# A change to a kernel

A Trainium2 kernel in raw Bass. Each change is traced through the code before it is run; then its result is given, and at the end why.

## The inputs

From the reference program:

~~~python
kernel_name = 'mk_gnn_preln_d2_gnn_r64_c79a39'
~~~

The reference program's inputs, by name, type and shape:

~~~text
x: float32 [100000, 128]
src: int32 [25000]
dst: int32 [25000]
edge_attr_128: float32 [25000, 128]
edge_attr_32: float32 [25000, 32]
edge_weight: float32 [25000]
L0_gnn_Wk: float32 [128, 128]
L0_gnn_Wq: float32 [128, 128]
L0_gnn_Wv: float32 [128, 128]
L0_gnn_W_dis: float32 [1, 8]
L0_gnn_W_beta: float32 [384, 1]
L0_gnn_ln1_g: float32 [128]
L0_gnn_ln1_b: float32 [128]
L0_gnn_W_ff1: float32 [128, 256]
L0_gnn_W_ff2: float32 [256, 128]
L1_gnn_w_in: float32 [128, 64]
L1_gnn_b_in: float32 [64]
L1_gnn_w_f1: float32 [32, 64]
L1_gnn_b_f1: float32 [64]
L1_gnn_w_f2: float32 [64, 64]
L1_gnn_b_f2: float32 [64]
L1_gnn_w_o1: float32 [64, 128]
L1_gnn_b_o1: float32 [128]
L1_gnn_w_o2: float32 [128, 128]
L1_gnn_b_o2: float32 [128]
~~~

## The kernel

This version passes the check below. Parts that the changes do not touch are left out, as marked.

~~~python
import concourse.bass as bass
from concourse import mybir
from contextlib import ExitStack
F32 = mybir.dt.float32
I32 = mybir.dt.int32
ALU = mybir.AluOpType
ACT = mybir.ActivationFunctionType
P = 128
T = 4
R = P * T
U = 4
EPS = 1e-5
# ... lines 13 to 16 left out
class At:
# ... lines 18 to 20 left out
    def slot(self, n, back=0):
        return (self.m - back) % n
    def done(self, back=0):
        return self.ones(self.m - back + 1)
    def landed(self, back=0, parts=1):
        return self.sixteens((self.m - back) // self.slots + 1, parts)
    def count(self, per, j, back=0):
        return self.rounds * (self.per_round * per) + ((self.m - back) * per + j)
    def row(self, eng, per):
        if isinstance(self.rounds, int):
            return self.m * per
        return eng.snap(self.rounds * (self.per_round * per) + self.m * per)
    def row_back(self, eng, groups, per):
        if isinstance(self.rounds, int):
            return (groups - 1 - self.m) * per
        return eng.snap((groups - 1 - self.m) * per - self.rounds * (self.per_round * per))
def walk(eng, ticks, pieces, parts=(1,), a_round=U, depth=5):
    last = max(lag for _, lag, _ in pieces)
# ... lines 39 to 51 left out
    with eng.Fori(first, rounds) as q:
        counts = {}
        for kind in dict.fromkeys(kind for kind, _, _ in pieces):
# ... lines 55 to 57 left out
            ones = {c: eng.snap(q * per + c) for c in range(low, per + 2)}
            sixteens = {(c, n): eng.snap(q * (16 * n * turns) + 16 * n * c)
# ... lines 60 to 69 left out
EACH = Groups(1, U)
SPARSE = Groups(4, 2)
ROUND = 8
def after(eng, sem, value):
    if not isinstance(value, int) or value > 0:
        eng.wait_ge(sem, value)
def held(eng, passed, sem, value):
    if not isinstance(value, int):
        eng.wait_ge(sem, value)
        eng.sem_inc(passed, 1)
    elif value > 0:
        eng.wait_ge(sem, value)
def build(nc, x, attrT, fT, w_col, w_row, src_col, dst_col, next_col, src_row, dst_row,
          Wk, Wq, Wv, W_dis, W_beta, ln1_g, ln1_b, W_ff1, W_ff2,
          w_in, b_in, w_f1, b_f1, w_f2, b_f2, w_o1, b_o1, w_o2, b_o2, out):
    N, D = x.shape
    HEADS = W_dis.shape[1]
    F = W_ff1.shape[1]
    H2 = F // P
# ... lines 89 to 91 left out
    assert GROUPS == SPARSE.every * EG
# ... lines 93 to 100 left out
    with ctx:
        def sb(name, shape, dt=F32):
            return ctx.enter_context(nc.sbuf_tensor(name, shape, dt))
# ... lines 104 to 107 left out
        def sems(*names):
            return [sem(n) for n in names]
        bank = ctx.enter_context(nc.psum_tensor("bank", [P, 8, R], F32))
        class Stats:
            def __init__(self, name, n, sb):
                self.n = n
                self.bn = sb(name + "_bn", [P, 2, n, 6])
                self.dif = sb(name + "_dif", [P, 2, n])
                self.spread = sb(name + "_spread", [P, 2, n])
                self.sq = sb(name + "_sq", [P, 2, n])
                self.mean = sb(name + "_mean", [P, 2, n])
# ... lines 119 to 141 stand in the diff
                   .then_inc(self.roots, 1)
# ... lines 143 to 160 stand in the diff
        z_bias = sb("z_bias", [P, H2])
        eps_col = sb("eps_col", [P, 1])
        half_col = sb("half_col", [P, 1])
        tiny_col = sb("tiny_col", [HEADS, 1])
        wb_x = sb("wb_x", [P, D])
        wb_d = sb("wb_d", [P, D])
# ... lines 167 to 189 left out
        consts_loaded, made, sp_passed, pool_passed, pe_passed, made_too, c_dve, c_act, c_pe, zeroed, agg_zero = sems(
            "consts_loaded", "made", "sp_passed", "pool_passed", "pe_passed", "made_too", "c_dve", "c_act", "c_pe", "zeroed", "agg_zero")
# ... lines 192 to 206 left out
        def named(prefix, words):
            return sems(*(f"{prefix}_{w}" for w in words.split()))
# ... lines 209 to 211 left out
        def fsb(name, shape, dt=F32):
            sizes = dict(zip("abc", shape[1:]))
            width = 1
            for n in sizes.values():
                width *= n
            part = room[0:shape[0], taken[0]:taken[0] + width]
            taken[0] += width
            assert taken[0] <= ROOM, name
            part = part if dt == F32 else part.bitcast(dt)
            names = " ".join(sizes)
            return part.rearrange(f"p ({names}) -> p {names}", **sizes) if len(sizes) > 1 else part
# ... lines 223 to 246 left out
        f_st = Stats("f_st", 2 * T, fsb)
        f_loaded, f_got, f_xd_out, f_q_out = (ring(n, 2) for n in ("f_loaded", "f_got", "f_xd_out", "f_q_out"))
        (f_xn_done, f_tr_done, f_h_done, f_kqv_done, f_kv_done, f_flags_done, f_prod_done, f_l_done, f_pen_done,
         f_carry_done, f_max_done, f_was_done, f_args_done, f_exps_done, f_den_done, f_lden_done, f_rden_done,
         f_rlast_done, f_spread_done, f_ev_done, f_sum_done, f_q_done) = named("f", (
             "xn_done tr_done h_done kqv_done kv_done flags_done prod_done l_done pen_done carry_done max_done was_done "
             "args_done exps_done den_done lden_done rden_done rlast_done spread_done ev_done sum_done q_done"))
        TR_S = K_ = A_ = 4
        TR_D = Q_ = E_ = 5
        V_ = R_ = 6
        L_ = 7
        d_x = fsb("d_x", [P, U, T, D])
        d_xc = fsb("d_xc", [P, U, T, D])
        d_out = fsb("d_out", [P, 2, T, D])
        d_u = fsb("d_u", [P, U, T, D])
        d_un = fsb("d_un", [P, 2, T, D])
        d_unT = fsb("d_unT", [P, R])
        d_rz = fsb("d_rz", [P, H2, R])
# ... lines 265 to 279 stand in the diff
                eng.wait_ge(landed, 16 * parts * ((count - 1 - k) // len(ring) + 1))
        def nxt(eng, sem, a, groups):
            if isinstance(a.rounds, int) and a.m == groups - 1:
                eng.wait_ge(sem, a.done())
            else:
                eng.wait_ge(sem, a.done(-1))
        def first_of(a):
            return isinstance(a.rounds, int) and a.m == 0
        def nodes_stored(eng):
            all_of(eng, f_q_out, EG)
            all_of(eng, f_xd_out, EG)
            all_of(eng, d_stored, GROUPS)
        def edges_over(eng):
            for done in (b_totc_done, b_out_done, b_idx_done):
                eng.wait_ge(done, EG)
        def node_rows(dram, at):
            at = min(at, N - R) if isinstance(at, int) else at
            return dram[bass.ds(at, R), :].rearrange("(p j) d -> p j d", j=T)
        def spill(dram, at):
            return dram[bass.ds(at, P), :].rearrange("p (j d) -> p j d", j=T)
        def col_of(dram, at):
            return dram[bass.ds(at, P), :]
        def tiles(b):
            return bank[:, b].rearrange("p (j d) -> p j d", j=T)
# ... lines 304 to 309 left out
        c_b = c_row[:].rearrange("p (a d) -> p a d", a=1).to_broadcast([P, T, D])
        with nc.Block() as block:
            @block.sync
            def _(sp):
                for dst, src in LOADS:
                    sp.dma_start(dst, src).then_inc(consts_loaded, 16)
# ... lines 316 to 322 left out
                def f_load(a):
                    k = a.slot(2)
                    at_p, at_r = a.row(sp, P), a.row(sp, R)
                    held(sp, sp_passed, f_l_done, a.done(2))
# ... lines 327 to 331 left out
                def f_spill_rows(a):
                    at_p = a.row(sp, P)
                    held(sp, sp_passed, f_got[a.slot(2)], a.landed(0, 2 * T))
                    sp.dma_start(spill(xd_dram, at_p), f_x[:, a.slot(2), T:]).then_inc(f_xd_out[a.slot(2)], 16)
                def f_spill_q(a):
                    at_r = a.row(sp, R)
                    held(sp, sp_passed, f_q_done, a.done())
                    sp.dma_start(q_dram[:, bass.ds(at_r, R)], f_q[:, a.slot(2)]).then_inc(f_q_out[a.slot(2)], 16)
                def d_load(a):
                    k, at = a.slot(U), a.row(sp, R)
                    held(sp, sp_passed, d_u_done, a.done(U))
                    held(sp, sp_passed, d_xc_done, a.done(U))
                    sp.dma_start(d_x[:, k], node_rows(x, at)).then_inc(d_loaded[k], 16)
                def d_store(a):
                    k, at = a.slot(U), a.row(sp, R)
                    held(sp, sp_passed, d_out_done, a.done())
                    if isinstance(at, int) and at > N - R:
                        held(sp, sp_passed, d_stored[a.slot(U, 1)], a.landed(1))
                    sp.dma_start(node_rows(out, at), d_out[:, a.slot(2)]).then_inc(d_stored[k], 16)
                walk(sp, GROUPS, [(SPARSE, 3, f_load), (EACH, 0, d_load), (SPARSE, 9, f_spill_rows), (SPARSE, 18, f_spill_q),
                                  (EACH, 9, d_store)], (1, 2 * T), ROUND)
                nodes_stored(sp)
            @block.gpsimd
# ... lines 355 to 360 stand in the diff
                pool.iota(trash_i[:], pattern=[[P, T]], base=TRASH, channel_multiplier=1).then_inc(made, 1)
                pool.wait_ge(zeroed, 1)
                pool.affine_select(out=ident[:], in_=ident[:], compare_op=ALU.not_equal, fill=1.0, base=0,
                                   pattern=[[-1, P]], channel_multiplier=1).then_inc(made, 1)
                pool.affine_select(out=upper[:], in_=upper[:], compare_op=ALU.is_gt, fill=0.0, base=0,
# ... lines 366 to 378 left out
                def f_gathers(tiles_of_rows):
                    def step(a):
                        k = a.slot(2)
                        if tiles_of_rows[0] == 0:
                            held(pool, pool_passed, f_loaded[k], a.landed(0, 5))
                            held(pool, pool_passed, f_xn_done, a.done(2))
                            held(pool, pool_passed, f_xd_out[k], a.landed(2))
                        for i in tiles_of_rows:
                            gather(pool, f_x[:, k, i], x, f_idx[:, k, i // T, i % T:i % T + 1], N - 1, f_got[k])
                    return step
                def d_base(a):
# ... lines 390 to 395 stand in the diff
                    held(pool, pool_passed, d_stored[a.slot(U, 2)], a.landed(2))
# ... lines 397 to 403 stand in the diff
                dve.memset(tiny_col[:], 1e-16)
                dve.memset(ones_col[:], 1.0)
                dve.memset(half_col[:], 0.5).then_inc(c_dve, 1)
                dve.wait_ge(consts_loaded, ALL_LOADED)
                dve.tensor_scalar(w1_g[:], w1_raw[:], g_col[:, 0:1], None, ALU.mult)
                dve.tensor_tensor(wb_he_col[:], wb_he[:, 0:1], wb_he[:, 1:2], ALU.add)
                dve.tensor_tensor(wb_row[:], wb_x[:], wb_d[:], ALU.subtract).then_inc(c_dve, 1)
                dve.wait_ge(c_act, 3)
                dve.scalar_tensor_tensor(ssp_b[:], b_o1_col[:], 0.0, ssp_ln[:], ALU.max, ALU.add).then_inc(c_dve, 1)
                dve.wait_ge(c_dve, 3)
# ... lines 414 to 419 stand in the diff
                    f_st.on_vector(dve, a, f_x[:, a.slot(2)])
                def f_normed(a):
                    s = a.slot(2)
                    f_st.wait_rstd(dve, a)
                    after(dve, f_tr_done, a.done(1))
                    for j in range(2 * T):
                        last = dve.tensor_scalar(f_xn[:, j], f_x[:, s, j], f_st.mean[:, s, j:j + 1],
                                                 f_st.rstd[:, s, j:j + 1], ALU.subtract, ALU.mult)
                    last.then_inc(f_xn_done, 1)
                def f_flags(a):
                    s = k = a.slot(2)
                    dve.wait_ge(f_loaded[k], a.landed(0, 5))
# ... lines 432 to 441 left out
                    dve.tensor_scalar(f_pen[:], f_same[:], 1.0, FAR, ALU.subtract, ALU.mult).then_inc(f_pen_done, 1)
                def f_products(a):
                    dve.wait_ge(f_kv_done, a.done())
                    after(dve, f_l_done, a.done(1))
                    dve.tensor_tensor(f_prod[:], f_kT[:], bank[:, Q_], ALU.mult).then_inc(f_prod_done, 1)
                def f_maxima(a):
# ... lines 448 to 451 left out
                    dve.tensor_tensor_scan(f_max[:, s, 1:R + 1], f_pen[:], bank[0:HEADS, L_], f_max[:, s, 0:1], ALU.add,
                                           ALU.max).then_inc(f_max_done, 1)
                    dve.tensor_tensor(f_was[:, 0:1], f_max[:, s, 0:1], f_pen[:, 0:1], ALU.add)
                    dve.wait_ge(f_max_done, a.done())
                    dve.tensor_tensor(f_was[:, 1:R], f_max[:, s, 1:R], f_pen[:, 1:R], ALU.add).then_inc(f_was_done, 1)
                    after(dve, f_exps_done, a.done(1))
                    dve.tensor_tensor(f_arg[:, 1], bank[0:HEADS, L_], f_max[:, s, 1:R + 1], ALU.subtract)
                    dve.wait_ge(f_was_done, a.done())
                    dve.tensor_tensor(f_arg[:, 0], f_was[:], f_max[:, s, 1:R + 1], ALU.subtract).then_inc(f_args_done, 1)
                def f_denominators(a):
                    s = a.slot(2)
                    dve.wait_ge(f_exps_done, a.done())
                    dve.tensor_tensor_scan(f_den[:, s], f_ae[:, 0], f_ae[:, 1], 0.0 if first_of(a) else f_den[:, 1 - s, R - 1:R],
                                           ALU.mult, ALU.add).then_inc(f_den_done, 1)
                def f_divisors(a):
                    dve.wait_ge(f_rden_done, a.done())
                    after(dve, f_spread_done, a.done(1))
                    dve.tensor_tensor(f_rlast[:], f_rden[:], f_last[:], ALU.mult).then_inc(f_rlast_done, 1)
                def f_sums(a):
# ... lines 471 to 473 left out
                    dve.tensor_tensor(f_ev[:], f_vT[:, s], bank[:, E_], ALU.mult).then_inc(f_ev_done, 1)
                    dve.wait_ge(f_ev_done, a.done())
                    after(dve, f_q_done, a.done(2))
                    dve.tensor_tensor_scan(f_sum[:, s], bank[:, A_], f_ev[:], 0.0 if first_of(a) else f_sum[:, 1 - s, R - 1:R],
                                           ALU.mult, ALU.add).then_inc(f_sum_done, 1)
                    dve.wait_ge(f_sum_done, a.done())
                    after(dve, f_q_out[s], a.landed(2))
                    dve.tensor_tensor(f_q[:, s], f_sum[:, s], bank[:, R_], ALU.mult).then_inc(f_q_done, 1)
                def d_stats(a):
                    dve.wait_ge(d_loaded[a.slot(U)], a.landed())
                    d_xst.on_vector(dve, a, d_x[:, a.slot(U)])
                def d_centred(a):
                    s, k = a.slot(2), a.slot(U)
                    d_xst.wait_mean(dve, a)
                    after(dve, d_y_done, a.done(U))
                    for j in range(T):
# ... lines 490 to 496 stand in the diff
                    for j in range(T):
                        last = dve.scalar_tensor_tensor(d_junk[:, j], d_u[:, k, j], 1.0, wb_row[:], ALU.mult, ALU.mult,
                                                        accum_out=d_dot[:, s, j:j + 1])
                    last.then_inc(d_dot_done, 1)
                def d_logits(a):
                    s = a.slot(2)
                    dve.wait_ge(d_dot_done, a.done())
                    d_xst.wait_rstd(dve, a)
                    dve.tensor_tensor(d_arg[:, s], d_dot[:, s], d_xst.rstd[:, s], ALU.mult).then_inc(d_arg_done, 1)
                def d_gates(a):
                    s = a.slot(2)
                    dve.wait_ge(d_ex_done, a.done())
                    dve.tensor_scalar(d_exp1[:, s], d_ex[:, s], 1.0, None, ALU.add).then_inc(d_exp1_done, 1)
                    dve.wait_ge(d_exp1_done, a.done())
                    dve.reciprocal(d_beta[:, s], d_exp1[:, s]).then_inc(d_beta_done, 1)
                    dve.wait_ge(d_beta_done, a.done())
                    dve.tensor_tensor(d_scale[:, s], d_beta[:, s], d_xst.rstd[:, s], ALU.mult).then_inc(d_scale_done, 1)
# ... lines 514 to 546 stand in the diff
                                   (SPARSE, 13, f_sums), (SPARSE, 11, f_divisors), (SPARSE, 7, f_flags), (SPARSE, 9, f_maxima),
                                   (SPARSE, 10, f_denominators)], (1, 5, 2 * T), ROUND)
            @block.scalar
            def _(act):
                act.preload_act_table_set("natural_log_exp_and_others")
                act.wait_ge(consts_loaded, ALL_LOADED)
# ... lines 553 to 555 left out
                act.activation(ssp_exp[:], ssp_abs[:], ACT.Exp, scale=-1.0).then_inc(c_act, 1)
                act.wait_ge(c_act, 2)
                act.activation(ssp_ln[:], ssp_exp[:], ACT.Ln, scale=0.5, bias=half_col[:, 0:1]).then_inc(c_act, 1)
                act.wait_ge(c_dve, 5)
                def f_roots(a):
                    f_st.wait_mean(act, a)
                    f_st.on_scalar(act, a)
# ... lines 563 to 572 left out
                def f_exps(a):
                    act.wait_ge(f_args_done, a.done())
                    after(act, f_spread_done, a.done(1))
                    act.activation(f_ae[:], f_arg[:], ACT.Exp).then_inc(f_exps_done, 1)
                def f_reciprocals(a):
                    act.wait_ge(f_den_done, a.done())
                    act.activation(f_lden[:], f_den[:, a.slot(2)], ACT.Ln, bias=tiny_col[:, 0:1]).then_inc(f_lden_done, 1)
                    act.wait_ge(f_lden_done, a.done())
                    after(act, f_rlast_done, a.done(1))
                    act.activation(f_rden[:], f_lden[:], ACT.Exp, scale=-1.0).then_inc(f_rden_done, 1)
                def d_exps(a):
                    s = a.slot(2)
                    act.wait_ge(d_arg_done, a.done())
                    act.activation(d_ex[:, s], d_arg[:, s], ACT.Exp, scale=-1.0).then_inc(d_ex_done, 1)
                def d_roots(a):
                    d_xst.wait_mean(act, a)
                    d_xst.on_scalar(act, a)
                def d_roots_of_w(a):
                    act.wait_ge(d_uvar_done, a.done())
                    d_ust.on_scalar(act, a, d_uvar)
                def d_transposed(a):
                    act.wait_ge(d_tr_done, a.done())
                    act.activation(d_unT[:], bank[:, D_TR], ACT.Copy).then_inc(d_unT_done, 1)
                def d_hidden(a):
                    act.wait_ge(d_z_done, a.done())
                    after(act, d_o_done, a.done(1))
                    for h in range(H2):
# ... lines 600 to 614 stand in the diff
                                   (EACH, 4, d_last_norm), (EACH, 1, d_transposed), (SPARSE, 6, f_relus),
                                   (SPARSE, 7, f_keys)], (1,), ROUND)
            @block.tensor
            def _(pe):
                pe.wait_ge(consts_loaded, ALL_LOADED)
                pe.wait_ge(c_dve, 4)
# ... lines 621 to 626 stand in the diff
                    pe.wait_ge(f_xn_done, a.done())
                    after(pe, f_q_done, a.done(2))
                    for e, to in enumerate((TR_S, TR_D)):
                        for j in range(T):
                            last = pe.transpose(bank[:, to, j * P:(j + 1) * P], f_xn[:, e * T + j], ident[:])
                    last.then_inc(f_tr_done, 1)
                def f_products(a):
                    k = a.slot(2)
                    pe.wait_ge(f_loaded[k], a.landed(0, 5))
# ... lines 636 to 651 left out
                def d_transposes(a):
                    s = a.slot(2)
                    pe.wait_ge(d_un_done, a.done())
                    after(pe, d_unT_done, a.done(1))
                    for j in range(T):
                        last = pe.transpose(bank[:, D_TR, j * P:(j + 1) * P], d_un[:, s, j], ident[:])
                    last.then_inc(d_tr_done, 1)
                def d_up(a):
# ... lines 660 to 666 stand in the diff
                    after(pe, d_y_done, a.done(1))
                    for j in range(T):
                        for h in range(H2):
                            last = pe.matmul(tiles(D_O)[:, j], d_rz[:, h, j * P:(j + 1) * P], w2_sb[:, h],
                                             start=(h == 0), stop=(h == H2 - 1))
                    last.then_inc(d_o_done, 1)
                walk(pe, GROUPS, [(EACH, 2, d_down), (SPARSE, 12, f_spreads), (EACH, 1, d_transposes), (SPARSE, 6, f_transposes),
                                  (EACH, 1, d_up), (SPARSE, 6, f_products), (SPARSE, 8, f_logits)], (1, 5), ROUND)
# ... lines 675 to 678 left out
        sp_passed, pool_passed, pe_passed = sems("sp_passed_too", "pool_passed_too", "pe_passed_too")
# ... lines 680 to 715 left out
        (b_dot, b_arg0, b_arg, b_ex, b_exp1, b_beta, b_nbeta, b_scale, b_nm, b_flag, b_away, b_jump) = (
            fsb("b_" + n, [P, T]) for n in "dot arg0 arg ex exp1 beta nbeta scale nm flag away jump".split())
        b_xst, b_wst, b_yst, b_zst = (Stats(n, T, fsb) for n in ("b_xst", "b_wst", "b_yst", "b_zst"))
        b_loaded, b_put, b_added, b_lead_out = ring("b_loaded"), ring("b_put"), ring("b_added"), ring("b_lead_out")
        (b_next_done, b_g_done, b_tr_done, b_u_done, b_dot_done, b_arg0_done, b_arg_done, b_ex_done, b_exp1_done,
# ... lines 721 to 724 left out
         b_jump_done, b_idx_done, b_more_done, b_out_idx_done) = named("b", (
             "next_done g_done tr_done u_done dot_done arg0_done arg_done ex_done exp1_done beta_done nbeta_done "
             "a_done w_done un_done utr_done unT_done z_done rz_done o_done y_done nm_done yn_done x1_done "
             "out_done u1_done u1tr_done u1T_done hh_done fl_done abs_done exp_done ln_done pos_done ssp_done w2_done "
# ... lines 729 to 746 left out
        (c_tr_done, c_aT_done, c_z_done, c_abs_done, c_exp_done, c_ln_done, c_pos_done, c_ssp_done, c_o_done,
         c_res_done) = named("c", "tr_done aT_done z_done abs_done exp_done ln_done pos_done ssp_done o_done res_done")
        C_TR, C_Z, C_O = 0, 1, 2
        with nc.Block() as block:
            @block.sync
            def _(sp):
                def b_load(a):
                    k = a.slot(U)
                    at_p, at_r = a.row_back(sp, EG, P), a.row_back(sp, EG, R)
                    held(sp, sp_passed, b_xij_done, a.done(U))
# ... lines 757 to 765 left out
                def b_spill_lead(a):
                    at_p = a.row_back(sp, EG, P)
                    held(sp, sp_passed, b_idx_done, a.done())
                    sp.dma_start(col_of(lead_dram, at_p), b_agg_idx[:, a.slot(U)]).then_inc(b_lead_out[a.slot(U)], 16)
                walk(sp, EG, [(EACH, 0, b_load), (EACH, 6, b_spill_lead)], (1, T))
                all_of(sp, b_lead_out, EG)
                def c1_step(a, lag):
                    k = a.slot(U)
                    at_p = a.row(sp, P)
                    if lag == 0:
                        held(sp, sp_passed, c_got[k], a.landed(U, T))
                        sp.dma_start(c_idx[:, k], col_of(src_col, at_p)).then_inc(c_ready[k], 16)
                    if lag == 3:
                        held(sp, sp_passed, c_got[k], a.landed(0, T))
                        sp.dma_start(spill(y_dram, at_p), c_y[:, k]).then_inc(c_spilled[k], 16)
                walk(sp, EG, [(EACH, 0, lambda a: c1_step(a, 0)), (EACH, 3, lambda a: c1_step(a, 3))], parts=(1, T))
                all_of(sp, c_spilled, EG)
                def c2_step(a, lag):
                    k = a.slot(U)
                    at_p = a.row(sp, P)
                    held(sp, sp_passed, c_stored[k], a.landed(U, T))
# ... lines 787 to 789 left out
                walk(sp, EG, [(EACH, 0, lambda a: c2_step(a, 0))], parts=(1, T))
                all_of(sp, c_stored, EG, T)
            @block.gpsimd
            def _(pool):
                def b_store(a):
                    k, s = a.slot(U), a.slot(2)
                    held(pool, pool_passed, b_x1_done, a.done())
                    held(pool, pool_passed, b_put[a.slot(U, 2)], a.landed(2, T))
                    pool.tensor_tensor(b_out[:, s], b_x1[:], c_b, ALU.add).then_inc(b_out_done, 1)
                    held(pool, pool_passed, b_out_done, a.done())
                    held(pool, pool_passed, b_out_idx_done, a.done())
                    for j in range(T):
                        scatter(pool, out, b_out_idx[:, k, j:j + 1], b_out[:, s, j], N - 1, b_put[k])
                def b_add(a):
                    k, s = a.slot(U), a.slot(2)
                    held(pool, pool_passed, b_idx_done, a.done())
                    held(pool, pool_passed, b_totc_done, a.done())
                    held(pool, pool_passed, b_added[a.slot(U, 1)], a.landed(1, T))
                    for j in range(T):
                        pool.indirect_dma_start(agg, bass.IndirectOffsetOnAxis(ap=b_agg_idx[:, k, j:j + 1], axis=0),
                                                b_tot[:, s, j], None, bounds_check=AGG_ROWS - 1, oob_is_err=True,
                                                compute_op=ALU.add).then_inc(b_added[k], 16)
                walk(pool, EG, [(EACH, 3, b_add), (EACH, 2, b_store)], (1, T))
                all_of(pool, b_put, EG, T)
                all_of(pool, b_added, EG, T)
                def c1_step(a, lag):
                    k = a.slot(U)
                    held(pool, pool_passed, c_ready[k], a.landed())
                    held(pool, pool_passed, c_spilled[k], a.landed(U))
                    for j in range(T):
                        gather(pool, c_y[:, k, j], out, c_idx[:, k, j:j + 1], N - 1, c_got[k])
                walk(pool, EG, [(EACH, 0, lambda a: c1_step(a, 0))])
                all_of(pool, c_got, EG, T)
                def c2_step(a, lag):
                    k = a.slot(U)
                    if lag == 0:
                        held(pool, pool_passed, c_ready2[k], a.landed(0, 3))
                        held(pool, pool_passed, c_tr_done, a.done(U))
                        for j in range(T):
                            gather(pool, c_agg[:, k, j], agg, c_idx2[:, k, j:j + 1], N - 1, c_got2[k])
                    if lag == 2:
                        held(pool, pool_passed, c_res_done, a.done())
                        held(pool, pool_passed, c_stored[a.slot(U, 1)], a.landed(1, T))
                        for j in range(T):
                            scatter(pool, out, c_lead[:, k, j:j + 1], c_res[:, a.slot(2), j], N - 1, c_stored[k])
                walk(pool, EG, [(EACH, 0, lambda a: c2_step(a, 0)), (EACH, 2, lambda a: c2_step(a, 2))], parts=(1, 3, T))
            @block.vector
            def _(dve):
                dve.memset(b_ssp[FF:FF + 1, :], 1.0)
                def b_back(a):
                    s, k = a.slot(2), a.slot(U)
                    dve.wait_ge(b_loaded[k], a.landed(0, 9))
# ... lines 842 to 845 left out
                    dve.tensor_tensor_scan(b_g[:, s, ::-1], b_next[:, ::-1], b_q[:, k, ::-1],
                                           0.0 if first_of(a) else b_g[:, 1 - s, 0:1], ALU.mult, ALU.add).then_inc(b_g_done, 1)
                def b_centred(a):
                    s, k = a.slot(2), a.slot(U)
                    xs = b_x[:, k]
                    b_xst.on_vector(dve, a, xs)
                    b_xst.wait_mean(dve, a)
                    after(dve, b_w_done, a.done(1))
                    for j in range(T):
                        last = dve.tensor_scalar(b_u[:, j], xs[:, j], b_xst.mean[:, s, j:j + 1], 0.0, ALU.subtract, ALU.max)
                    last.then_inc(b_u_done, 1)
                    dve.wait_ge(b_u_done, a.done())
                    for j in range(T):
                        last = dve.scalar_tensor_tensor(b_junk[:, j], b_u[:, j], 1.0, wb_row[:], ALU.mult, ALU.mult,
                                                        accum_out=b_dot[:, j:j + 1])
                    last.then_inc(b_dot_done, 1)
                def b_logits(a):
# ... lines 863 to 865 left out
                    dve.tensor_tensor(b_arg0[:], b_dot[:], b_xst.rstd[:, s], ALU.mult).then_inc(b_arg0_done, 1)
                    dve.wait_ge(b_arg0_done, a.done())
                    dve.wait_ge(b_tr_done, a.done())
                    dve.tensor_tensor(b_arg[:], b_arg0[:], bank[:, B_T, GATE:GATE + T], ALU.add).then_inc(b_arg_done, 1)
                def b_gates(a):
                    s = a.slot(2)
                    dve.wait_ge(b_ex_done, a.done())
                    dve.tensor_scalar(b_exp1[:], b_ex[:], 1.0, None, ALU.add).then_inc(b_exp1_done, 1)
# ... lines 874 to 876 left out
                    dve.tensor_tensor(b_scale[:], b_beta[:], b_xst.rstd[:, s], ALU.mult)
                    dve.tensor_scalar(b_nbeta[:], b_beta[:], -1.0, 1.0, ALU.mult, ALU.add).then_inc(b_nbeta_done, 1)
                    dve.wait_ge(b_nbeta_done, a.done())
                    for j in range(T):
                        last = dve.tensor_scalar(b_a[:, j], tiles(B_HE)[:, j], b_nbeta[:, j:j + 1], None, ALU.mult)
# ... lines 882 to 884 left out
                    for j in range(T):
                        last = dve.scalar_tensor_tensor(b_w[:, s, j], b_u[:, j], b_scale[:, j:j + 1], b_a[:, j],
                                                        ALU.mult, ALU.add)
                    last.then_inc(b_w_done, 1)
                    dve.wait_ge(b_w_done, a.done())
                    b_wst.on_vector(dve, a, b_w[:, s])
                def b_normed(a):
# ... lines 892 to 894 left out
                    for j in range(T):
                        last = dve.tensor_scalar(b_un[:, j], b_w[:, s, j], b_wst.mean[:, s, j:j + 1],
                                                 b_wst.rstd[:, s, j:j + 1], ALU.subtract, ALU.mult)
                    last.then_inc(b_un_done, 1)
                def b_residual(a):
# ... lines 900 to 902 left out
                    dve.tensor_tensor(b_y[:], b_w[:, s], tiles(B_O), ALU.add).then_inc(b_y_done, 1)
                    dve.wait_ge(b_y_done, a.done())
                    b_yst.on_vector(dve, a, b_y)
                def b_sources(a):
                    s, k = a.slot(2), a.slot(U)
                    dve.wait_ge(b_loaded[k], a.landed(0, 9))
# ... lines 909 to 911 left out
                    after(dve, b_put[k], a.landed(U, T))
                    dve.scalar_tensor_tensor(b_out_idx[:, k], b_more[:], float(N + 1), b_idx[:, k, 1], ALU.mult, ALU.add)\
# ... lines 914 to 920 left out
                    for j in range(T):
                        last = dve.tensor_tensor(b_tri[:, j], b_eq[:, j, j * P:(j + 1) * P], upper[:], ALU.mult)
                    last.then_inc(b_tri_done, 1)
                def b_filters(a):
                    dve.wait_ge(b_ln_done, a.done())
                    after(dve, b_w2_done, a.done(1))
                    dve.tensor_tensor(b_ssp[0:FF, :], b_pos[:], b_ln[:], ALU.add).then_inc(b_ssp_done, 1)
                def b_shift(a):
                    s = a.slot(2)
                    b_yst.wait_rstd(dve, a)
                    dve.scalar_tensor_tensor(b_nm[:], b_yst.mean[:, s], -1.0, b_yst.rstd[:, s], ALU.mult, ALU.mult)\
                       .then_inc(b_nm_done, 1)
                def b_result(a):
# ... lines 934 to 936 left out
                    dve.tensor_tensor(b_x1[:], b_yn[:], b_x[:, k], ALU.add).then_inc(b_x1_done, 1)
                    dve.wait_ge(b_x1_done, a.done())
                    b_zst.on_vector(dve, a, b_x1)
                    b_zst.wait_mean(dve, a)
                    after(dve, b_u1tr_done, a.done(1))
                    for j in range(T):
                        last = dve.tensor_scalar(b_u1[:, j], b_x1[:, j], b_zst.mean[:, s, j:j + 1], 0.0, ALU.subtract, ALU.max)
                    last.then_inc(b_u1_done, 1)
                def b_messages(a):
# ... lines 946 to 948 left out
                    for j in range(T):
                        last = dve.scalar_tensor_tensor(b_hh[:, j], bank[:, B_W, j * FF:(j + 1) * FF],
                                                        b_zst.rstd[:, s, j:j + 1], b_in_row[:], ALU.mult, ALU.add)
# ... lines 952 to 957 left out
                def b_rows(a):
# ... lines 959 to 961 left out
                    dve.tensor_tensor(b_away[:], trash[:], b_srcf[:, s], ALU.subtract).then_inc(b_away_done, 1)
                    dve.wait_ge(b_away_done, a.done())
                    dve.tensor_tensor(b_jump[:], b_flag[:], b_away[:], ALU.mult).then_inc(b_jump_done, 1)
# ... lines 965 to 967 left out
                    dve.tensor_tensor(b_agg_idx[:, k], b_srcf[:, s], b_jump[:], ALU.add).then_inc(b_idx_done, 1)
# ... lines 969 to 972 left out
                def c_step(a, lag):
# ... lines 974 to 976 left out
                    dve.scalar_tensor_tensor(c_ssp[:], c_ln[:], ssp_b[:, 0:1], c_pos[:], ALU.subtract, ALU.add).then_inc(c_ssp_done, 1)
                    dve.wait_ge(c_o_done, a.done())
                    dve.wait_ge(c_ready2[k], a.landed(0, 3))
                    after(dve, c_stored[a.slot(U, 2)], a.landed(2, T))
                    dve.tensor_tensor(c_res[:, s], c_y2[:, k], tiles(C_O), ALU.add).then_inc(c_res_done, 1)
                walk(dve, EG, [(EACH, 0, lambda a: c_step(a, 0))], parts=(1, 3, T))
            @block.scalar
            def _(act):
# ... lines 985 to 987 left out
                def b_exps(a):
                    act.wait_ge(b_arg_done, a.done())
                    act.activation(b_ex[:], b_arg[:], ACT.Exp, scale=-1.0).then_inc(b_ex_done, 1)
# ... lines 991 to 1002 left out
                def b_softplus(a):
                    act.wait_ge(b_fl_done, a.done())
                    act.activation(b_abs[:], bank[0:FF, B_F], ACT.Abs, bias=bf1_col[:, 0:1]).then_inc(b_abs_done, 1)
                    after(act, b_ssp_done, a.done(1))
                    act.activation(b_pos[:], bank[0:FF, B_F], ACT.Relu, bias=bf1_col[:, 0:1]).then_inc(b_pos_done, 1)
                    act.wait_ge(b_abs_done, a.done())
                    act.activation(b_exp[:], b_abs[:], ACT.Exp, scale=-1.0).then_inc(b_exp_done, 1)
                    act.wait_ge(b_exp_done, a.done())
                    act.activation(b_ln[:], b_exp[:], ACT.Ln, scale=0.5, bias=half_col[0:FF, 0:1]).then_inc(b_ln_done, 1)
# ... lines 1012 to 1014 left out
                def b_last_norm(a):
# ... lines 1016 to 1018 left out
                    for j in range(T):
                        last = act.activation(b_yn[:, j], b_y[:, j], ACT.Identity, bias=b_nm[:, j:j + 1],
                                              scale=b_yst.rstd[:, s, j:j + 1])
# ... lines 1022 to 1037 left out
                def c_step(a, lag):
# ... lines 1039 to 1041 left out
                    act.activation(c_abs[:], bank[:, C_Z], ACT.Abs, bias=b_o1_col[:, 0:1]).then_inc(c_abs_done, 1)
                    after(act, c_ssp_done, a.done(1))
                    act.activation(c_pos[:], bank[:, C_Z], ACT.Relu, bias=b_o1_col[:, 0:1]).then_inc(c_pos_done, 1)
                    act.wait_ge(c_abs_done, a.done())
                    act.activation(c_exp[:], c_abs[:], ACT.Exp, scale=-1.0).then_inc(c_exp_done, 1)
                    act.wait_ge(c_exp_done, a.done())
                    act.activation(c_ln[:], c_exp[:], ACT.Ln, scale=0.5, bias=half_col[:, 0:1]).then_inc(c_ln_done, 1)
                walk(act, EG, [(EACH, 0, lambda a: c_step(a, 0))])
            @block.tensor
            def _(pe):
# ... lines 1052 to 1084 left out
                def b_filters_hidden(a):
                    k = a.slot(U)
                    pe.wait_ge(b_loaded[k], a.landed(0, 9))
# ... lines 1088 to 1144 left out
def kernel(**inputs):
# ... lines 1146 to 1159 left out
    src, dst, weight = filled(given['src'], n), filled(given['dst'], n), filled(given['edge_weight'], 0)
# ... lines 1161 to 1182 left out
~~~

## The check

Each version is built for the chip and then run in the instruction-level simulator with its race detector on. The run must end, and the outputs must be finite and agree with the reference within bounds. A version can fail by a data race, a semaphore race, a deadlock, NaN or inf, wrong values, a read of memory that it has not written, or a refusal by the build. The simulator fills memory that was never written with NaN and refuses most reads of bytes that still belong to an earlier tile. The race detector takes semaphore waits and drains, with what follows from them, as order. Queue order serves between TensorE's matmuls and transposes, except in the row-tile case below; on another engine it does not order a compute instruction's write after an earlier compute instruction's read, whatever the distance. It also counts as data races, when nothing orders them, two engines on one PSUM bank and 32-partition quadrant, reads included; two matmuls from different row tiles of one tiling mode into one bank and quadrant; and two Pool instructions in which different Q7 cores both read or both write the same 16 partitions, the cores being counted from each operand's start partition. A wait on an engine's compute instruction covers its earlier compute instructions. Most reads of SBUF or PSUM bytes last written under another tensor's name are refused, padding included.

## Change 1, to the kernel above

~~~diff
--- before.py
+++ after.py
@@ -119,23 +119,40 @@
                 self.var = sb(name + "_var", [P, 2, n])
                 self.ln = sb(name + "_ln", [P, 2, n])
                 self.rstd = sb(name + "_rstd", [P, 2, n])
-                self.steps, self.roots = sems(name + "_steps", name + "_roots")
+                self.read, self.steps, self.roots = sems(name + "_read", name + "_steps", name + "_roots")
             def on_vector(self, dve, a, src):
+                self.statistics(dve, a, src)
+                self.combine(dve, a)
+            def statistics(self, dve, a, src):
                 s = a.slot(2)
                 for j in range(self.n):
                     last = dve.bn_stats(self.bn[:, s, j], src[:, j])
-                last.then_inc(self.steps, 1)
-                dve.wait_ge(self.steps, a.count(4, 1))
-                of = lambda c: self.bn[:, s, :, c]
-                dve.tensor_tensor(self.dif[:, s], of(1), of(4), ALU.subtract).then_inc(self.steps, 1)
-                dve.tensor_tensor(self.spread[:, s], of(2), of(5), ALU.add)
-                dve.wait_ge(self.steps, a.count(4, 2))
-                dve.scalar_tensor_tensor(self.mean[:, s], self.dif[:, s], -0.5, of(1), ALU.mult, ALU.add)
+                last.then_inc(self.read, 1)
+            def of(self, s, c):
+                return self.bn[:, s, :, c]
+            def combine(self, dve, a):
+                s = a.slot(2)
+                dve.wait_ge(self.read, a.done())
+                dve.tensor_tensor(self.dif[:, s], self.of(s, 1), self.of(s, 4), ALU.subtract).then_inc(self.steps, 1)
+                dve.tensor_tensor(self.spread[:, s], self.of(s, 2), self.of(s, 5), ALU.add)
+                dve.wait_ge(self.steps, a.count(3, 1))
+                dve.scalar_tensor_tensor(self.mean[:, s], self.dif[:, s], -0.5, self.of(s, 1), ALU.mult, ALU.add)
                 dve.scalar_tensor_tensor(self.sq[:, s], self.dif[:, s], 0.25, self.dif[:, s], ALU.mult, ALU.mult)\
                    .then_inc(self.steps, 1)
-                dve.wait_ge(self.steps, a.count(4, 3))
+                dve.wait_ge(self.steps, a.count(3, 2))
                 dve.scalar_tensor_tensor(self.var[:, s], self.spread[:, s], 1.0 / D, self.sq[:, s], ALU.mult, ALU.add)\
                    .then_inc(self.steps, 1)
+            def combine_on_pool(self, pool, a, passed):
+                s = a.slot(2)
+                held(pool, passed, self.read, a.done())
+                pool.tensor_tensor(self.dif[:, s], self.of(s, 1), self.of(s, 4), ALU.subtract).then_inc(self.steps, 1)
+                pool.tensor_tensor(self.spread[:, s], self.of(s, 2), self.of(s, 5), ALU.add)
+                held(pool, passed, self.steps, a.count(4, 1))
+                pool.tensor_tensor(self.sq[:, s], self.dif[:, s], self.dif[:, s], ALU.mult).then_inc(self.steps, 1)
+                held(pool, passed, self.steps, a.count(4, 2))
+                pool.tensor_scalar(self.mean[:, s], self.sq[:, s], D / 4.0, None, ALU.mult).then_inc(self.steps, 1)
+                held(pool, passed, self.steps, a.count(4, 3))
+                pool.tensor_tensor(self.var[:, s], self.mean[:, s], self.spread[:, s], ALU.add).then_inc(self.steps, 1)
             def on_scalar(self, act, a, var=None):
                 s = a.slot(2)
                 act.activation(self.ln[:, s], (self.var if var is None else var)[:, s], ACT.Ln, bias=eps_col[:, 0:1])\
@@ -143,18 +160,20 @@
                 act.wait_ge(self.roots, a.count(2, 1))
                 act.activation(self.rstd[:, s], self.ln[:, s], ACT.Exp, scale=-0.5).then_inc(self.roots, 1)
             def wait_mean(self, eng, a):
-                eng.wait_ge(self.steps, a.count(4, 4))
+                eng.wait_ge(self.steps, a.count(3, 3))
             def wait_rstd(self, eng, a):
                 eng.wait_ge(self.roots, a.count(2, 2))
         ident = sb("ident", [P, P])
         upper = sb("upper", [P, P])
         ones_col = sb("ones_col", [P, 1])
+        mean_of = sb("mean_of", [P, P])
         head_of = sb("head_of", [P, HEADS])
         head_to = sb("head_to", [HEADS, P])
         trash = sb("trash", [P, T])
         trash_i = sb("trash_i", [P, T], I32)
         w1_raw = sb("w1_raw", [P, F])
         w1_g = sb("w1_g", [P, F])
+        w1_c = sb("w1_c", [P, F])
         w2_sb = sb("w2_sb", [P, H2, D])
         g_col = sb("g_col", [P, 1])
         b_col = sb("b_col", [P, 1])
@@ -265,15 +284,16 @@
         d_y = fsb("d_y", [P, 2, T, D])
         d_yn = fsb("d_yn", [P, 2, T, D])
         d_junk = fsb("d_junk", [P, T, D])
-        (d_dot, d_arg, d_ex, d_exp1, d_beta, d_scale, d_scale2, d_uvar, d_t, d_nm) = (
-            fsb("d_" + n, [P, 2, T]) for n in "dot arg ex exp1 beta scale scale2 uvar t nm".split())
-        d_xst, d_ust, d_yst = Stats("d_xst", T, fsb), Stats("d_ust", T, fsb), Stats("d_yst", T, fsb)
+        (d_dot, d_arg, d_ex, d_exp1, d_beta, d_scale, d_scale2, d_uvar, d_t, d_ysum, d_ymean, d_ysq, d_yln, d_yrstd, d_nm) = (
+            fsb("d_" + n, [P, 2, T]) for n in "dot arg ex exp1 beta scale scale2 uvar t ysum ymean ysq yln yrstd nm".split())
+        d_squares = fsb("d_squares", [P, T, D])
+        d_xst, d_ust = Stats("d_xst", T, fsb), Stats("d_ust", T, fsb)
         d_loaded, d_stored = ring("d_loaded"), ring("d_stored")
         (d_u_done, d_dot_done, d_arg_done, d_ex_done, d_exp1_done, d_beta_done, d_scale_done, d_scale2_done, d_uvar_done,
          d_t_done, d_un_done, d_tr_done, d_unT_done, d_z_done, d_rz_done, d_o_done, d_y_done, d_nm_done, d_yn_done,
-         d_xc_done, d_out_done) = named("d", (
+         d_xc_done, d_out_done, d_ymean_done, d_squares_done, d_yroots) = named("d", (
              "u_done dot_done arg_done ex_done exp1_done beta_done scale_done scale2_done uvar_done t_done un_done "
-             "tr_done unT_done z_done rz_done o_done y_done nm_done yn_done xc_done out_done"))
+             "tr_done unT_done z_done rz_done o_done y_done nm_done yn_done xc_done out_done ymean_done squares_done yroots"))
         D_TR, D_Z, D_O = 0, 1, 3
         def all_of(eng, ring, count, parts=1):
             for k, landed in enumerate(ring):
@@ -355,6 +375,7 @@
             def _(pool):
                 pool.memset(ident[:], 0.0)
                 pool.memset(upper[:], 1.0)
+                pool.memset(mean_of[:], 1.0 / D)
                 pool.memset(head_of[:], float(D // HEADS) ** -0.5)
                 pool.memset(head_to[:], 1.0)
                 pool.memset(zeros[:], 0.0).then_inc(zeroed, 1)
@@ -390,6 +411,14 @@
                     held(pool, pool_passed, d_out_done, a.done(U))
                     held(pool, pool_passed, d_loaded[a.slot(U)], a.landed())
                     pool.tensor_tensor(d_xc[:, a.slot(U)], d_x[:, a.slot(U)], c_b, ALU.add).then_inc(d_xc_done, 1)
+                def d_moments(a):
+                    d_ust.combine_on_pool(pool, a, pool_passed)
+                def d_normed(a):
+                    s = a.slot(2)
+                    held(pool, pool_passed, d_t_done, a.done())
+                    held(pool, pool_passed, d_tr_done, a.done(2))
+                    t = d_t[:, s].rearrange("p (j a) -> p j a", a=1).to_broadcast([P, T, D])
+                    pool.tensor_tensor(d_un[:, s], d_u[:, a.slot(U)], t, ALU.mult).then_inc(d_un_done, 1)
                 def d_result(a):
                     held(pool, pool_passed, d_yn_done, a.done())
                     held(pool, pool_passed, d_xc_done, a.done())
@@ -397,7 +426,8 @@
                     pool.tensor_tensor(d_out[:, a.slot(2)], d_yn[:, a.slot(2)], d_xc[:, a.slot(U)], ALU.add)\
                         .then_inc(d_out_done, 1)
                 walk(pool, GROUPS, [(EACH, 4, d_result), (SPARSE, 1, f_gathers((0, 1, 2))), (SPARSE, 2, f_gathers((3, 4, 5))),
-                                    (SPARSE, 3, f_gathers((6, 7))), (EACH, 0, d_base)], (1, 5), ROUND)
+                                    (SPARSE, 3, f_gathers((6, 7))), (EACH, 0, d_base), (EACH, 1, d_normed), (EACH, 0, d_moments)],
+                     (1, 5), ROUND)
             @block.vector
             def _(dve):
                 dve.memset(eps_col[:], EPS)
@@ -414,6 +444,7 @@
                 dve.tensor_copy(ssp_rep[:], ssp_b[:, 0:1].to_broadcast([P, P])).then_inc(c_dve, 1)
                 dve.wait_ge(c_pe, 1)
                 dve.tensor_copy(z_bias[:], bank[:, 0, 0:H2])
+                dve.tensor_tensor(w1_c[:], w1_g[:], bank[:, 2, 0:F], ALU.subtract)
                 dve.tensor_tensor(c_row[:], bank[:, 1, 0:D], b_o2_row[:], ALU.add).then_inc(c_dve, 1)
                 def f_stats(a):
                     dve.wait_ge(f_got[a.slot(2)], a.landed(0, 2 * T))
@@ -490,7 +521,8 @@
                         last = dve.tensor_scalar(d_u[:, k, j], d_x[:, k, j], d_xst.mean[:, s, j:j + 1], 0.0, ALU.subtract, ALU.max)
                     last.then_inc(d_u_done, 1)
                     dve.wait_ge(d_u_done, a.done())
-                    d_ust.on_vector(dve, a, d_u[:, k])
+                    after(dve, d_uvar_done, a.done(2))
+                    d_ust.statistics(dve, a, d_u[:, k])
                 def d_dots(a):
                     s, k = a.slot(2), a.slot(U)
                     dve.wait_ge(d_u_done, a.done())
@@ -514,33 +546,28 @@
                     dve.wait_ge(d_scale_done, a.done())
                     dve.tensor_tensor(d_scale2[:, s], d_scale[:, s], d_scale[:, s], ALU.mult).then_inc(d_scale2_done, 1)
                     dve.wait_ge(d_scale2_done, a.done())
-                    d_ust.wait_mean(dve, a)
-                    dve.tensor_tensor(d_uvar[:, s], d_scale2[:, s], d_ust.var[:, s], ALU.mult).then_inc(d_uvar_done, 1)
+                    dve.wait_ge(d_ust.steps, a.count(4, 4))
+                    dve.scalar_tensor_tensor(d_uvar[:, s], d_scale2[:, s], 1.0 / D, d_ust.var[:, s], ALU.mult, ALU.mult)\
+                       .then_inc(d_uvar_done, 1)
                 def d_normed(a):
-                    s, k = a.slot(2), a.slot(U)
+                    s = a.slot(2)
                     d_ust.wait_rstd(dve, a)
+                    after(dve, d_un_done, a.done(2))
                     dve.tensor_tensor(d_t[:, s], d_scale[:, s], d_ust.rstd[:, s], ALU.mult).then_inc(d_t_done, 1)
-                    dve.wait_ge(d_t_done, a.done())
-                    after(dve, d_tr_done, a.done(2))
-                    for j in range(T):
-                        last = dve.tensor_scalar(d_un[:, s, j], d_u[:, k, j], d_ust.mean[:, s, j:j + 1], d_t[:, s, j:j + 1],
-                                                 ALU.subtract, ALU.mult)
-                    last.then_inc(d_un_done, 1)
                 def d_residual(a):
                     s, k = a.slot(2), a.slot(U)
                     dve.wait_ge(d_o_done, a.done())
                     after(dve, d_yn_done, a.done(2))
                     for j in range(T):
                         last = dve.scalar_tensor_tensor(d_y[:, s, j], d_u[:, k, j], d_scale[:, s, j:j + 1],
-                                                        tiles(D_O)[:, j], ALU.mult, ALU.add)
+                                                        tiles(D_O)[:, j], ALU.mult, ALU.add, accum_out=d_ysum[:, s, j:j + 1])
                     last.then_inc(d_y_done, 1)
                     dve.wait_ge(d_y_done, a.done())
-                    d_yst.on_vector(dve, a, d_y[:, s])
+                    dve.tensor_scalar(d_ymean[:, s], d_ysum[:, s], -1.0 / D, None, ALU.mult).then_inc(d_ymean_done, 1)
                 def d_shift(a):
                     s = a.slot(2)
-                    d_yst.wait_rstd(dve, a)
-                    dve.scalar_tensor_tensor(d_nm[:, s], d_yst.mean[:, s], -1.0, d_yst.rstd[:, s], ALU.mult, ALU.mult)\
-                       .then_inc(d_nm_done, 1)
+                    dve.wait_ge(d_yroots, a.count(2, 2))
+                    dve.tensor_tensor(d_nm[:, s], d_ymean[:, s], d_yrstd[:, s], ALU.mult).then_inc(d_nm_done, 1)
                 walk(dve, GROUPS, [(EACH, 4, d_shift), (EACH, 1, d_logits), (EACH, 3, d_residual),
                                    (SPARSE, 8, f_products), (EACH, 0, d_stats), (EACH, 1, d_gates), (SPARSE, 6, f_normed),
                                    (EACH, 0, d_centred), (EACH, 1, d_normed), (EACH, 0, d_dots), (SPARSE, 4, f_stats),
@@ -600,15 +627,24 @@
                         last = act.activation(d_rz[:, h], bank[:, D_Z + h], ACT.Relu, bias=z_bias[:, h:h + 1])
                     last.then_inc(d_rz_done, 1)
                 def d_roots_of_y(a):
-                    d_yst.wait_mean(act, a)
-                    d_yst.on_scalar(act, a)
+                    s = a.slot(2)
+                    act.wait_ge(d_ymean_done, a.done())
+                    after(act, d_squares_done, a.done(1))
+                    for j in range(T):
+                        last = act.activation(d_squares[:, j], d_y[:, s, j], ACT.Square, bias=d_ymean[:, s, j:j + 1],
+                                              accum_out=d_ysq[:, s, j:j + 1])
+                    last.then_inc(d_squares_done, 1)
+                    act.wait_ge(d_squares_done, a.done())
+                    act.activation(d_yln[:, s], d_ysq[:, s], ACT.Ln, scale=1.0 / D, bias=eps_col[:, 0:1]).then_inc(d_yroots, 1)
+                    act.wait_ge(d_yroots, a.count(2, 1))
+                    act.activation(d_yrstd[:, s], d_yln[:, s], ACT.Exp, scale=-0.5).then_inc(d_yroots, 1)
                 def d_last_norm(a):
                     s = a.slot(2)
                     act.wait_ge(d_nm_done, a.done())
                     after(act, d_out_done, a.done(2))
                     for j in range(T):
                         last = act.activation(d_yn[:, s, j], d_y[:, s, j], ACT.Identity, bias=d_nm[:, s, j:j + 1],
-                                              scale=d_yst.rstd[:, s, j:j + 1])
+                                              scale=d_yrstd[:, s, j:j + 1])
                     last.then_inc(d_yn_done, 1)
                 walk(act, GROUPS, [(EACH, 1, d_exps), (EACH, 2, d_hidden), (SPARSE, 5, f_roots), (SPARSE, 10, f_exps), (SPARSE, 11, f_reciprocals),
                                    (EACH, 3, d_roots_of_y), (EACH, 0, d_roots), (EACH, 1, d_roots_of_w),
@@ -621,6 +657,7 @@
                 pe.wait_ge(made_too, 1)
                 for h in range(H2):
                     pe.matmul(bank[:, 0, h:h + 1], w1_raw[:, h * P:(h + 1) * P], b_col[:], start=True, stop=True)
+                pe.matmul(bank[:, 2, 0:F], mean_of[:], w1_g[:], start=True, stop=True)
                 pe.matmul(bank[:, 1, 0:D], ssp_rep[:], w_o2_sb[:], start=True, stop=True).then_inc(c_pe, 1)
                 pe.wait_ge(c_dve, 5)
                 def f_transposes(a):
@@ -660,7 +697,7 @@
                     pe.wait_ge(d_unT_done, a.done())
                     after(pe, d_rz_done, a.done(1))
                     for h in range(H2):
-                        last = pe.matmul(bank[:, D_Z + h], w1_g[:, h * P:(h + 1) * P], d_unT[:], start=True, stop=True)
+                        last = pe.matmul(bank[:, D_Z + h], w1_c[:, h * P:(h + 1) * P], d_unT[:], start=True, stop=True)
                     last.then_inc(d_z_done, 1)
                 def d_down(a):
                     pe.wait_ge(d_rz_done, a.done())
~~~

### Trace

1. The hunks, in order.
- Stats gains a `read` semaphore. `on_vector` splits into `statistics` and `combine` (`steps` now 3 per trip), and `combine_on_pool` is new (4 per trip).
- `wait_mean` now waits for `count(3, 3)`.
- New SBUF tensors `mean_of` [P,P] and `w1_c` [P,F].
- `d_yst` gives way to five [P,2,T] buffers, `d_squares`, and semaphores `d_ymean_done`, `d_squares_done`, `d_yroots`.
- Pool memsets `mean_of` and gains `d_normed` (lag 1) and `d_moments` (lag 0).
- DVE setup writes `w1_c` from bank 2. `d_centred` does statistics only. `d_gates` scales by 1/D. `d_normed` writes only `d_t`. `d_residual` accumulates `d_ysum`. `d_shift` reads `d_ymean`.
- ACT computes squares, logarithm and root of y.
- PE adds a setup matmul into bank 2, and `d_up` reads `w1_c`.

2. Setup. `tiles` fits T*D in 512, so D = 128. `D_Z` = 1 and `D_O` = 3 leave two hidden banks, so H2 = 2, F = 256, and `bank[:, 2, 0:F]` is 1 KiB in one bank. PE reads `w1_g` after `c_dve` 4; its write precedes increment 2. DVE reads bank 2 after `c_pe` 1, carried by a later matmul. `w1_c` precedes the `c_row` instruction that makes `c_dve` 5, and PE waits for 5 before the walk. That wait also orders DVE's bank 2 read before `d_up` writes bank 2. `tensor_tensor` has one PSUM input, which is legal.

3. Who orders `mean_of` before its matmul? Its memset stands before the `zeros` memset with `.then_inc(zeroed, 1)`, and Pool waits `zeroed` 1 before `affine_select`. PE waits `made_too` 1; the increment is in a left-out line. PE already needs it for constants, and a Pool increment after the `zeroed` wait covers the memset.

4. Is the algebra right? The matmul gives each column of `w1_g` its mean over partitions, in every row. So (u·t) @ `w1_c` equals t(u − mean u) @ `w1_g`, the old product. Variance was spread/D + dif²/4. Pool forms dif²·32 + spread = D·var, and `d_gates` multiplies by `1.0 / D`. `d_ymean` is −sum/D; Square with that bias sums (y − mean)², and Ln has scale 1/D and eps. `d_nm` = −mean·rstd, the old sign. Values agree.

5. Stats on DVE. Trip 0: `read` 1, `steps` 1 (dif), 2 (sq), 3 (var). Trip 1 waits for 4, then 5. `mean` precedes sq, so 3 covers it. Can trip 2 overwrite slot 0 of `bn` too early? The wait for `count(3, 2)` at trip 0 covers the spread and mean reads. `spread` of trip 0 is read by var (increment 3), and trip 1's wait for 4 covers that. Every printed user of `steps` has the new multiplier; `d_ust` alone uses 4.

6. `d_ust` on Pool. Trip 0: dif 1, sq 2, mean 3, var 4, each RAW behind a `held`. `spread` has no increment, but 2 covers it. DVE at trip 2 rewrites `bn` slot 0 after `after(dve, d_uvar_done, a.done(2))`, value 1. That increment follows DVE's wait for `steps` 4, so Pool's reads are finished. Pool trip 2 waits `read` 3, after the same chain, so its rewrites of dif, spread, sq, mean and var are ordered against Pool's reads and DVE's read of var. All operands are SBUF starting at partition 0, so each core stays on its own partitions.

7. `d_normed` on Pool. It reads `d_t` after `d_t_done`, which transitively covers `d_u`. It writes `d_un[:, s]` after `d_tr_done` two back. `d_t[:, s]` views as [P,4,1] and broadcasts to [P,4,128]. DVE rewrites `d_t` after `d_un_done` two back. `d_u[:, k]` is rewritten four trips later after `d_y_done`, which depends on `d_o`, rz, z, unT, tr, and thus `d_un_done`; Pool's read is ordered.

8. The removed `dve.wait_ge(d_t_done, a.done())`: did anything else rest on it? `d_t`(a−2) reads `d_scale[:, s]`, and `d_gates`(a) rewrites it on DVE, where queue order does not protect a read. In tick a+1, `d_residual`(a−2) comes earlier and waits `d_o_done`(a−2), which reaches back to `d_t_done`(a−2). So the write is ordered. ACT's rewrite of `d_ust.rstd` follows `d_uvar_done`(a), behind the same point.

9. The y buffers. `d_ysum`(a) could overwrite a value still read by `d_ymean`(a−2). `after(dve, d_yn_done, a.done(2))` comes first; that yn waits `d_nm_done`, which waits `d_yroots`, whose squares waited `d_ymean_done`(a−2). The same wait covers rewrites of `d_ymean` and `d_y`. `d_ysq`: ACT waited `count(2, 1)` after Ln(a−2). `d_yln` and `d_yrstd` are written after `d_ymean_done`(a), itself behind `d_yn_done`(a−2), hence behind Exp and all readers. `d_squares` has its own wait one back. `d_yroots` is raised only by ACT, in order: 1, 2, 3, 4.

10. Cycles. Tick t: DVE `d_gates`(t−1) needs Pool `d_moments`(t−1), last in Pool tick t−1. That tick's `d_result`(t−5) needs ACT `d_last_norm`(t−5), tick t−1, which stands before `d_transposed`(t−2), the one needing Pool `d_normed`(t−2). `d_last_norm` needs `d_shift`(t−5), first in DVE tick t−1, on a root from ACT tick t−2. Taking lags as ticks (the body of `walk` is left out), Pool's first gathers at tick 4g+1 wait for SP `f_load`(g), tick 4g+3. That needs PE `f_logits`(g−2), tick 4g, and `d_load`(4g+2), which needs u and xc of trip 4g−2. PE tick 4g needs `d_un`(4g−1), Pool tick 4g, already earlier. At g = 0 these waits vanish. In the last ticks no wait looks forward, so the drain follows the same order. No cycle appears.

11. Legality and space. `accum_out` on `scalar_tensor_tensor` is already used by `d_dots`; here one input is PSUM, the outputs SBUF. The Trainium skill's "ScalarE: Activation LUTs" lists Square among the functions and an accumulator output; its table membership costs time, not values. `fsb` grows by about 1.8 KiB net and fixed SBUF by 1.5 KiB; `ROOM` is left out. Semaphores grow by 8 (seven `read`, three new, two gone), and the printed names appear to stay below the 256 in the skill's overview.

12. Weighing. No fault was found. Remaining doubts are the unseen `ROOM`, the semaphore total and the unseen `made_too` increment. The riskiest new access is DVE's rewrite of `d_ust.bn` while Pool may still read it, closed by `after(dve, d_uvar_done, a.done(2))`. The forecast is a pass.

Verdict before the run: it passes the check (chance of passing: 84 in 100).

### Result

The version deadlocked.

~~~text
DeadlockException: Deadlock detected!
simulate(): machine quiescent with 12 timeline(s) still parked — deadlock:
  Core 0: SP waits for PE, PE waits for PL, PL waits for SP.
  The program has branches, so an instruction said to be still to come may never run.
  Core 0: SP is stuck at I-143 (DMACopy, kernel.py:347): f_l_done (Sem129) is 0 and must be >= 1. PE I-7663 (Matmult, kernel.py:682) would add 1, but comes 9 instructions after I-7652, where PE is stuck; 10 more instructions would add to it.
  Core 0: PE is stuck at I-7652 (EventSemaphore, just before kernel.py:694): d_un_done (Sem168) is 7 and must be >= 8. PL I-904 (TensorTensor, kernel.py:421) would add 1, but comes 4 instructions after I-898, where PL is stuck; 28 more instructions would add to it.
  Core 0: PL is stuck at I-898 (TensorTensor, kernel.py:426): d_stored2 (Sem156) is 0 and must be >= 16. SP I-152 
~~~

## Trying a fix

The message, cut after naming SP, shows a ring of three. Pool holds at `d_stored2` 0 of 16: `d_result(4)` reuses the `d_out` slot of trip 2. PE holds at `d_un_done` 7 of 8, in `d_transposes(7)`. SP holds at `f_l_done` 0 of 1, in `f_load(2)`. With lags as ticks, SP tick 11 runs `f_load(2)` before `d_store(2)`; `f_logits(0)` follows `d_transposes(7)` in PE tick 8; and Pool tick 8 puts `d_result(4)` before `d_normed(7)`. Moving the `d_un` write to Pool, by `(EACH, 1, d_normed)` in its walk, closed the ring; step 10 missed the store wait. It would recur each fourth tick. A repair must free the store from `f_load`: its own need, `d_out_done`, is old. Reordering SP leaves the change's Pool work intact.

~~~diff
--- before.py
+++ after.py
@@ -369,6 +369,6 @@
                         held(sp, sp_passed, d_stored[a.slot(U, 1)], a.landed(1))
                     sp.dma_start(node_rows(out, at), d_out[:, a.slot(2)]).then_inc(d_stored[k], 16)
-                walk(sp, GROUPS, [(SPARSE, 3, f_load), (EACH, 0, d_load), (SPARSE, 9, f_spill_rows), (SPARSE, 18, f_spill_q),
-                                  (EACH, 9, d_store)], (1, 2 * T), ROUND)
+                walk(sp, GROUPS, [(EACH, 9, d_store), (SPARSE, 3, f_load), (EACH, 0, d_load), (SPARSE, 9, f_spill_rows),
+                                  (SPARSE, 18, f_spill_q)], (1, 2 * T), ROUND)
                 nodes_stored(sp)
             @block.gpsimd
~~~

SP tick 4g+3 now stores trip 4g-6, produced in Pool tick 4g-2, before it waits for PE tick 4g. Loads of tick 4g+2 need only trip 4g-2, so Pool tick 4g can advance. No semaphore, buffer or count changes, and `d_store` keeps its own waits. The left-out lines of `f_load`, the body of `walk`, and a race or value fault hidden by the deadlock remain as risks; a pass is likely. Chance of passing: 84 in 100.

The patched version passed the check.

The run confirms that storing before `f_load` clears the deadlock, and that no hidden fault shows; the patched version was not run on a chip. It cures the fault. It gives up little: from tick 9 on, a tick's loads stand behind `d_out_done` of nine trips back, a Pool step older than those that the waits of `d_load` and `f_load` already imply. Putting `d_normed` before `d_result` in Pool's walk would likely also do; that was not run. The ring can be opened at any of its links, so "A repair must free the store from `f_load`" was too strict.

## Why change 1 failed

Each queue meets its waits in program order; that rule comes from the code and the message. A wait therefore also carries every wait that stands before it in its own queue and before its producer in the producer's queue. Before the change DVE produced `d_un`, so PE's wait did not stand behind Pool's `d_result` of trip 4. A chip would hang too: the Trainium skill's "Debugging Trainium Hangs" lists an unsatisfiable set of semaphore waits as a cause.

The trace in hindsight. Step 10 went wrong. It placed `f_load`(g) at SP tick 4g+3 and its source `f_logits`(g−2) at PE tick 4g, then closed the chain with `d_un`(4g−1) in "Pool tick 4g, already earlier". What Pool does before `d_normed` in that tick was assumed harmless. For `d_result` only its `d_yn_done` side was followed, never the printed `held(pool, pool_passed, d_stored[a.slot(U, 2)], a.landed(2))`.

With that wait followed, and lags again taken as ticks because the body of `walk` is left out, the ring closes from printed lines but for the increment of `f_l_done`, which is in a left-out line, and the message shows the same three waits; "No cycle appears" was false. The claim that in the last ticks no wait looks forward was false too: once the wait is active, `d_result`(t−4) at Pool tick t needs the store of trip t−6, at SP tick t+3, up to the last trip. In the patched version that wait still looks forward, but no longer through the `f_load` of the same tick. Step 12 ranked the `d_ust.bn` rewrite as the main risk and left the store wait out.

To carry over. When a producer moves to another engine's queue, take every wait that stands before it there, buffer-release waits on DMA stores included. Follow each through the issuing queue's order, with lags as numbers, back to the consumer.
